# Edge counting in bfloat16, start gates removed from the gather and attention sums, and layer 2's record unpacking moved into its normalization

A Trainium2 kernel in raw Bass, reviewed for correctness before it was run.

## The reference

~~~python
import numpy as np
import jax
import jax.numpy as jnp
def _softmax(x, axis=-1):
    return jax.nn.softmax(x, axis=axis)
def _gelu(x):
    return jax.nn.gelu(x, approximate=True)
def _silu(x):
    return jax.nn.silu(x)
def _sigmoid(x):
    return jax.nn.sigmoid(x)
def _layernorm(x, axis=-1, eps=1e-05):
    m = jnp.mean(x, axis=axis, keepdims=True)
    v = jnp.var(x, axis=axis, keepdims=True)
    return (x - m) / jnp.sqrt(v + eps)
def _scatter_add(tgt, idx, src, axis=0):
    return tgt.at[idx].add(src)
def _segment_sum(src, seg, n):
    return jax.ops.segment_sum(src, seg, n)
kernel_name = 'mk_gnn_preln_d4_gnn_r8_a1b998'
def setup_inputs(seed: int=0):
    np.random.seed(seed)
    _w = jnp.asarray
    def _rec_inputs():
        import jax
        import jax.numpy as jnp
        _gk = jax.random.key(seed)
        x = -0.0002117 + 1 * jax.random.normal(jax.random.fold_in(_gk, 1), (6250, 256), jnp.float32)
        src = jax.random.randint(jax.random.fold_in(_gk, 2), (100000,), 0, 6250, jnp.int32)
        dst = jax.random.randint(jax.random.fold_in(_gk, 3), (100000,), 0, 6250, jnp.int32)
        _o = jnp.argsort(dst, stable=True)
        src = src[_o]
        dst = dst[_o]
        edge_type_11 = jax.random.randint(jax.random.fold_in(_gk, 13), (100000,), 0, 11, jnp.int32)
        edge_type_8 = jax.random.randint(jax.random.fold_in(_gk, 14), (100000,), 0, 8, jnp.int32)
        return (x, src, dst, edge_type_11, edge_type_8)
    x, src, dst, edge_type_11, edge_type_8 = _rec_inputs()
    def _L0_gnn_setup():
        import jax, jax.numpy as jnp
        import numpy as np
        NUM_NODES = 12500
        HIDDEN = 256
        NUM_EDGES = 200000
        def _sage_conv(x, edge_index, w_l, w_r, b):
            src, dst = (edge_index[0], edge_index[1])
            n = x.shape[0]
            nbr_sum = jax.ops.segment_sum(x[src], dst, num_segments=n)
            deg = jax.ops.segment_sum(jnp.ones((src.shape[0],), x.dtype), dst, num_segments=n)
            nbr_mean = nbr_sum / jnp.maximum(deg, 1.0)[:, None]
            return nbr_mean @ w_l.T + x @ w_r.T + b
        key = jax.random.key(seed)
        ks = jax.random.split(key, 8)
        def glorot(k, shape):
            lim = float(np.sqrt(6.0 / (shape[0] + shape[1])))
            return jax.random.uniform(k, shape, jnp.float32, -lim, lim)
        return {'node_features': jax.random.normal(ks[0], (NUM_NODES, HIDDEN), jnp.float32), 'w1_l': glorot(ks[1], (HIDDEN, HIDDEN)), 'w1_r': glorot(ks[2], (HIDDEN, HIDDEN)), 'b1': jnp.zeros((HIDDEN,), jnp.float32), 'w2_l': glorot(ks[3], (HIDDEN, HIDDEN)), 'w2_r': glorot(ks[4], (HIDDEN, HIDDEN)), 'b2': jnp.zeros((HIDDEN,), jnp.float32), 'edge_index': jax.random.randint(ks[5], (2, NUM_EDGES), 0, NUM_NODES, jnp.int64)}
    _L0_gnn_all = _L0_gnn_setup()
    _L0_gnn_in = {k: v for k, v in _L0_gnn_all.items() if k in ('w1_l', 'w1_r', 'b1', 'w2_l', 'w2_r', 'b2')}
    del _L0_gnn_all
    def _L1_gnn_setup():
        import jax, jax.numpy as jnp
        import numpy as np
        N, E, R, H, D = (3750, 37500, 8, 8, 32)
        IN_F = 256
        NEG_SLOPE = 0.2
        key = jax.random.key(seed)
        k = jax.random.split(key, 6)
        x = jax.random.normal(k[0], (N, IN_F), dtype=jnp.float32)
        W = jax.random.normal(k[1], (R, H * D, IN_F), dtype=jnp.float32) * 0.05
        attn_src = jax.random.normal(k[2], (H, D), dtype=jnp.float32) * 0.1
        attn_dst = jax.random.normal(k[3], (H, D), dtype=jnp.float32) * 0.1
        edge_index = jax.random.randint(k[4], (2, E), 0, N, dtype=jnp.int64) if jax.config.read('jax_enable_x64') else jax.random.randint(k[4], (2, E), 0, N, dtype=jnp.int32)
        edge_type = jax.random.randint(k[5], (E,), 0, R, dtype=edge_index.dtype)
        return dict(x=x, W=W, attn_src=attn_src, attn_dst=attn_dst, edge_index=edge_index, edge_type=edge_type)
    _L1_gnn_all = _L1_gnn_setup()
    _L1_gnn_in = {k: v for k, v in _L1_gnn_all.items() if k in ('W', 'attn_src', 'attn_dst')}
    del _L1_gnn_all
    def _L2_gnn_setup():
        import jax, jax.numpy as jnp
        import numpy as np
        N = 12500
        E = 400000
        D_IN = 256
        D_OUT = 256
        NUM_REL = 10
        key = jax.random.key(seed)
        k1, k2, k3, k4, k5, k6 = jax.random.split(key, 6)
        x = jax.random.normal(k1, (N, D_IN), dtype=jnp.float32)
        edge_index = jax.random.randint(k2, (2, E), 0, N, dtype=jnp.int64)
        rel = jax.random.randint(k3, (E,), 0, NUM_REL + 1, dtype=jnp.int64)
        stdv = 1.0 / np.sqrt(D_OUT)
        weight = jax.random.uniform(k4, (D_IN, D_OUT), dtype=jnp.float32, minval=-stdv, maxval=stdv)
        bias = jax.random.uniform(k5, (D_OUT,), dtype=jnp.float32, minval=-stdv, maxval=stdv)
        alpha = jax.random.normal(k6, (NUM_REL + 1, 1), dtype=jnp.float32)
        alpha = alpha.at[0].set(0.0)
        return {'x': x, 'edge_index': edge_index, 'rel': rel, 'weight': weight, 'bias': bias, 'alpha': alpha}
    _L2_gnn_all = _L2_gnn_setup()
    _L2_gnn_in = {k: v for k, v in _L2_gnn_all.items() if k in ('weight', 'bias', 'alpha')}
    del _L2_gnn_all
    def _L3_gnn_setup():
        import jax, jax.numpy as jnp
        import numpy as np
        N_NODES = 12500
        N_EDGES = 200000
        IN_DIM = 256
        HID = 64
        HEADS = 2
        OUT_DIM = 256
        NEG_SLOPE = 0.2
        key = jax.random.key(seed)
        ks = jax.random.split(key, 10)
        feat = jax.random.normal(ks[0], (N_NODES, IN_DIM), dtype=jnp.float32)
        src = jax.random.randint(ks[1], (N_EDGES,), 0, N_NODES)
        dst = jax.random.randint(ks[2], (N_EDGES,), 0, N_NODES)
        W = jax.random.normal(ks[3], (IN_DIM, HEADS * HID), dtype=jnp.float32) * 0.05
        attn_l = jax.random.normal(ks[4], (HEADS, HID), dtype=jnp.float32) * 0.05
        attn_r = jax.random.normal(ks[5], (HEADS, HID), dtype=jnp.float32) * 0.05
        gat_bias = jnp.zeros((HEADS * HID,), dtype=jnp.float32)
        lin_W = jax.random.normal(ks[6], (HEADS * HID, OUT_DIM), dtype=jnp.float32) * 0.05
        lin_b = jnp.zeros((OUT_DIM,), dtype=jnp.float32)
        return {'feat': feat, 'src': src, 'dst': dst, 'W': W, 'attn_l': attn_l, 'attn_r': attn_r, 'gat_bias': gat_bias, 'lin_W': lin_W, 'lin_b': lin_b}
    _L3_gnn_all = _L3_gnn_setup()
    _L3_gnn_in = {k: v for k, v in _L3_gnn_all.items() if k in ('W', 'attn_l', 'attn_r', 'gat_bias', 'lin_W', 'lin_b')}
    del _L3_gnn_all
    return {'x': x, 'src': src, 'dst': dst, 'edge_type_11': edge_type_11, 'edge_type_8': edge_type_8, 'L0_gnn_w1_l': _L0_gnn_in['w1_l'], 'L0_gnn_w1_r': _L0_gnn_in['w1_r'], 'L0_gnn_b1': _L0_gnn_in['b1'], 'L0_gnn_w2_l': _L0_gnn_in['w2_l'], 'L0_gnn_w2_r': _L0_gnn_in['w2_r'], 'L0_gnn_b2': _L0_gnn_in['b2'], 'L1_gnn_W': _L1_gnn_in['W'], 'L1_gnn_attn_src': _L1_gnn_in['attn_src'], 'L1_gnn_attn_dst': _L1_gnn_in['attn_dst'], 'L2_gnn_weight': _L2_gnn_in['weight'], 'L2_gnn_bias': _L2_gnn_in['bias'], 'L2_gnn_alpha': _L2_gnn_in['alpha'], 'L3_gnn_W': _L3_gnn_in['W'], 'L3_gnn_attn_l': _L3_gnn_in['attn_l'], 'L3_gnn_attn_r': _L3_gnn_in['attn_r'], 'L3_gnn_gat_bias': _L3_gnn_in['gat_bias'], 'L3_gnn_lin_W': _L3_gnn_in['lin_W'], 'L3_gnn_lin_b': _L3_gnn_in['lin_b']}
def reference(x, src, dst, edge_type_11, edge_type_8, L0_gnn_w1_l, L0_gnn_w1_r, L0_gnn_b1, L0_gnn_w2_l, L0_gnn_w2_r, L0_gnn_b2, L1_gnn_W, L1_gnn_attn_src, L1_gnn_attn_dst, L2_gnn_weight, L2_gnn_bias, L2_gnn_alpha, L3_gnn_W, L3_gnn_attn_l, L3_gnn_attn_r, L3_gnn_gat_bias, L3_gnn_lin_W, L3_gnn_lin_b):
    import jax
    import jax.numpy as jnp
    def _L0_gnn_ref(node_features, w1_l, w1_r, b1, w2_l, w2_r, b2, edge_index):
        import jax, jax.numpy as jnp
        import numpy as np
        NUM_NODES = 12500
        HIDDEN = 256
        NUM_EDGES = 200000
        def _sage_conv(x, edge_index, w_l, w_r, b):
            src, dst = (edge_index[0], edge_index[1])
            n = x.shape[0]
            nbr_sum = jax.ops.segment_sum(x[src], dst, num_segments=n)
            deg = jax.ops.segment_sum(jnp.ones((src.shape[0],), x.dtype), dst, num_segments=n)
            nbr_mean = nbr_sum / jnp.maximum(deg, 1.0)[:, None]
            return nbr_mean @ w_l.T + x @ w_r.T + b
        h = _sage_conv(node_features, edge_index, w1_l, w1_r, b1)
        h = jax.nn.relu(h)
        out = _sage_conv(h, edge_index, w2_l, w2_r, b2)
        return out
    def _L1_gnn_ref(x, W, attn_src, attn_dst, edge_index, edge_type):
        import jax, jax.numpy as jnp
        import numpy as np
        N, E, R, H, D = (3750, 37500, 8, 8, 32)
        IN_F = 256
        NEG_SLOPE = 0.2
        n = x.shape[0]
        r = W.shape[0]
        h, d = attn_src.shape
        h_all = jnp.einsum('nf,rof->rno', x, W).reshape(r, n, h, d)
        src, dst = (edge_index[0], edge_index[1])
        h_src = h_all[edge_type, src]
        h_dst = h_all[edge_type, dst]
        scores = jnp.einsum('ehd,hd->eh', h_src, attn_src) + jnp.einsum('ehd,hd->eh', h_dst, attn_dst)
        scores = jnp.where(scores > 0, scores, NEG_SLOPE * scores)
        amax = jnp.maximum(jax.ops.segment_max(scores, dst, num_segments=n), 0.0)
        w = jnp.exp(scores - amax[dst])
        denom = jax.ops.segment_sum(w, dst, num_segments=n) + 1e-12
        w = w / denom[dst]
        msg = h_src * w[..., None]
        out = jax.ops.segment_sum(msg, dst, num_segments=n)
        return out.reshape(n, h * d)
    def _L2_gnn_ref(x, edge_index, rel, weight, bias, alpha):
        import jax, jax.numpy as jnp
        import numpy as np
        N = 12500
        E = 400000
        D_IN = 256
        D_OUT = 256
        NUM_REL = 10
        w = alpha[rel, 0]
        support = x @ weight
        row, col = (edge_index[0], edge_index[1])
        out = jax.ops.segment_sum(w[:, None] * support[col], row, num_segments=x.shape[0])
        out = out + jax.ops.segment_sum(w[:, None] * support[row], col, num_segments=x.shape[0])
        return out + bias
    def _L3_gnn_ref(feat, src, dst, W, attn_l, attn_r, gat_bias, lin_W, lin_b):
        import jax, jax.numpy as jnp
        import numpy as np
        N_NODES = 12500
        N_EDGES = 200000
        IN_DIM = 256
        HID = 64
        HEADS = 2
        OUT_DIM = 256
        NEG_SLOPE = 0.2
        N = feat.shape[0]
        H, D = attn_l.shape
        h = (feat @ W).reshape(N, H, D)
        el = jnp.sum(h * attn_l[None], axis=-1)
        er = jnp.sum(h * attn_r[None], axis=-1)
        e = jax.nn.leaky_relu(el[src] + er[dst], NEG_SLOPE)
        m = jax.ops.segment_max(e, dst, num_segments=N)
        ee = jnp.exp(e - m[dst])
        s = jax.ops.segment_sum(ee, dst, num_segments=N)
        alpha = ee / s[dst]
        out = jax.ops.segment_sum(alpha[:, :, None] * h[src], dst, num_segments=N)
        out = out + gat_bias.reshape(1, H, D)
        out = jax.nn.relu(out.reshape(N, H * D))
        return jax.nn.relu(out @ lin_W + lin_b)
    edge_index = jnp.stack([src, dst])
    h = jnp.maximum(_layernorm(x, axis=-1), 0.0)
    x = x + _L0_gnn_ref(h, L0_gnn_w1_l, L0_gnn_w1_r, L0_gnn_b1, L0_gnn_w2_l, L0_gnn_w2_r, L0_gnn_b2, edge_index)
    h = jnp.maximum(_layernorm(x, axis=-1), 0.0)
    x = x + _L1_gnn_ref(h, L1_gnn_W, L1_gnn_attn_src, L1_gnn_attn_dst, edge_index, edge_type_8)
    h = jnp.maximum(_layernorm(x, axis=-1), 0.0)
    x = x + _L2_gnn_ref(h, edge_index, edge_type_11, L2_gnn_weight, L2_gnn_bias, L2_gnn_alpha)
    h = jnp.maximum(_layernorm(x, axis=-1), 0.0)
    x = x + _L3_gnn_ref(h, src, dst, L3_gnn_W, L3_gnn_attn_l, L3_gnn_attn_r, L3_gnn_gat_bias, L3_gnn_lin_W, L3_gnn_lin_b)
    return x
_drawn_inputs = setup_inputs
def setup_inputs(seed=0):
    import zlib
    import numpy as np
    out = dict(_drawn_inputs(seed))
    spreads = {'L0_gnn_b1': (0.0, 0.1),
     'L0_gnn_b2': (0.0, 0.1),
     'L3_gnn_gat_bias': (0.0, 0.8),
     'L3_gnn_lin_b': (0.0, 0.686)}
    factors = {'L1_gnn_attn_src': 2.861,
     'L1_gnn_attn_dst': 3.577,
     'L2_gnn_bias': 8.0,
     'L3_gnn_W': 3.541,
     'L3_gnn_attn_l': 8.0,
     'L3_gnn_attn_r': 8.0,
     'L3_gnn_lin_W': 2.897}
    for name, (base, spread) in spreads.items():
        noise = np.random.default_rng([zlib.crc32(name.encode()), seed]).standard_normal(out[name].shape)
        drawn = base * np.exp(spread * noise) if base else spread * noise
        out[name] = jnp.asarray(drawn.astype(out[name].dtype))
    for name, factor in factors.items():
        out[name] = (out[name] * factor).astype(out[name].dtype)
    return out
~~~

## The kernel before

This version passed the check below.

Parts that the change does not touch are left out, as marked.

~~~python
import math
from contextlib import ExitStack, contextmanager
import concourse.bass as bass
from concourse import mybir
F32 = mybir.dt.float32
BF16 = mybir.dt.bfloat16
I32 = mybir.dt.int32
ALU = mybir.AluOpType
ACT = mybir.ActivationFunctionType
AX_X = mybir.AxisListType.X
P = 128
N, D, E = 6250, 256, 100000
NB = -(-N // P)
NPAD = NB * P
LAST = N - (NB - 1) * P
EC = E // P
EREST = E - EC * P
CE = EC + 1
G = 8
RING = 2 * G
T = -(-(E // P + NB) // RING) * RING
NIT = T // RING
NH = T // G
U = 7
NI = NB // U
# ... lines 26 to 29 left out
BITS = P.bit_length()
ACCW = D + H1
NEG = 1e30
EPS = 1e-5
SCAT_HALVES = ((0, 6), (6, 11))
SG = 11
NSG = EC // SG
class Box:
# ... lines 38 to 46 left out
    def sb(self, name, shape, dt=F32):
        return self.stack.enter_context(self.nc.sbuf_tensor(f"{self.tag}_{name}", shape, dt))
    def ps(self, name, shape, dt=F32):
        return self.stack.enter_context(self.nc.psum_tensor(f"{self.tag}_{name}", shape, dt))
    def sem(self, name):
        self.sems.append(self.nc.alloc_semaphore(f"{self.tag}_{name}"))
        return self.sems[-1]
def setup_constants(nc, box, c):
# ... lines 55 to 62 left out
    with nc.Block() as block:
        @block.gpsimd
        def _(pool):
            pool.iota(c.iota[:, :], pattern=[[1, P]], base=0, channel_multiplier=0,
                      allow_small_or_imprecise_dtypes=True).then_inc(made, 1)
            pool.iota(diff[:, :], pattern=[[1, P]], base=0, channel_multiplier=-1,
                      allow_small_or_imprecise_dtypes=True).then_inc(made, 1)
        @block.vector
        def _(dve):
            nc.vector.memset(c.ones[:, :], 1.0)
            dve.wait_ge(made, 2)
            nc.vector.tensor_scalar(c.ident[:, :], diff[:, :], 0.0, None, ALU.is_equal)
            nc.vector.tensor_scalar(c.identb[:, :], diff[:, :], 0.0, None, ALU.is_equal)
            nc.vector.tensor_scalar(c.below[:, :], diff[:, :], 0.0, None, ALU.is_gt)
            nc.vector.tensor_scalar(c.upto[:, :], diff[:, :], 0.0, None, ALU.is_ge)
def sort_edges(nc, c, ends, t8_d, t11_d, alpha_d, rec_d, pads_d, todo_d, by_dst, by_src,
               x, x_d, h0_d):
    with Box(nc, "so") as box:
        raw = [box.sb(f"end{k}", [P, CE], I32) for k in range(2)]
        t8 = box.sb("t8", [P, CE], I32)
        t11 = box.sb("t11", [P, CE], I32)
        bucket_i = box.sb("bucket_i", [P, CE], I32)
        bucket = box.sb("bucket", [P, CE])
        rec = box.sb("rec", [P, CE, 4], I32)
        todo = box.sb("todo", [P, T, 5], I32)
        spare = box.sb("spare", [P, T], I32)
        pads = box.sb("pads", [P, T, 4], I32)
        onesw = box.sb("onesw", [P, CE], BF16)
        match = box.sb("match", [P, CE])
        run = box.sb("run", [P, CE])
        pos = box.sb("pos", [P, CE])
        posi = box.sb("posi", [P, CE], I32)
        slot_t = box.sb("slot_t", [P, CE], I32)
# ... lines 96 to 129 left out
        with nc.Block() as block:
            @block.sync
            def _(sp):
                sp.wait_ge(filled, 1)
                sources = ((ends[0], raw[0]), (ends[1], raw[1]), (t8_d, t8), (t11_d, t11))
                for d, s in sources:
                    sp.dma_start(s[:, 0:EC], d[0:EC * P].rearrange("(p c) -> p c", p=P)).then_inc(loaded, 16)
                    sp.dma_start(s[0:EREST, EC:CE], d[EC * P:E].rearrange("(p c) -> p c", c=1)).then_inc(loaded, 16)
                sp.dma_start(alpha[:, :], alpha_d.rearrange("r o -> o r").broadcast_to([P, R11])).then_inc(loaded, 16)
                for d in (rec_d, pads_d):
                    sp.dma_start(d.rearrange("(p t) f -> p t f", p=P), pads[:, :, :]).then_inc(padded, 16)
                for src, dst in node_rows(x_d, x):
                    sp.dma_start(dst, src).then_inc(x_loaded, 16)
                sp.wait_ge(todo_ready, 1)
                sp.dma_start(todo_d, todo[:, :, :]).then_inc(todo_stored, 16)
# ... lines 145 to 153 left out
            def _(pool):
                pool.iota(tile_no[:, :], pattern=[[1, T]], base=0, channel_multiplier=0,
                          allow_small_or_imprecise_dtypes=True).then_inc(iota_made, 1)
                pool.iota(spare[:, :], pattern=[[P, T]], base=P * T - EC * P, channel_multiplier=1).then_inc(iota_made, 1)
                pool.wait_ge(padded, 32)
                with nc.gpsimd.Fori(0, NSG) as g:
# ... lines 160 to 183 left out
            def _(pe):
                for k in range(2):
                    pe.wait_ge(counted, k + 1)
                    nc.tensor.matmul(ps_tot[:, :], c.ones[:, :], cnt[:, :], start=True, stop=True)
                    nc.tensor.matmul(ps_low[:, :], c.below[:, :], cnt[:, :], start=True, stop=True)
                    nc.tensor.matmul(ps_nT[:, :], cnt[:, :], c.ones[:, 0:1], start=True, stop=True).then_inc(summed, 1)
                    pe.wait_ge(nt_ready, k + 1)
                    nc.tensor.matmul(ps_end[:, :], c.upto[0:NB, 0:NB], nT[:, :], start=True, stop=True).then_inc(end_summed, 1)
# ... lines 192 to 195 left out
            def _(dve):
# ... lines 197 to 210 left out
                nc.vector.tensor_copy(todo[:, :, 4], spare[:, :])
                dve.wait_ge(loaded, 16 * 9)
                def place(k, records, order):
                    nc.vector.tensor_scalar(bucket_i[:, :], raw[k][:, :], 7, None, ALU.arith_shift_right)
                    nc.vector.tensor_copy(records[:, :, 0], raw[1 - k][:, :])
                    nc.vector.tensor_scalar(records[:, :, 1], raw[k][:, :], P - 1, None, ALU.bitwise_and)
                    nc.vector.tensor_copy(records[:, :, 2], t8[:, :])
                    nc.vector.tensor_copy(records[:, :, 3], t11[:, :])
                    dve.drain()
                    nc.vector.tensor_copy(bucket[:, :], bucket_i[:, :])
                    dve.drain()
                    with nc.vector.Fori(0, NB) as b:
                        nc.vector.tensor_scalar(match[:, :], bucket[:, :], c.iota[:, bass.ds(b, 1)], 0.0,
                                                ALU.is_equal, ALU.add, accum_out=cnt[:, bass.ds(b, 1)])
                        dve.drain()
                    dve.drain().then_inc(counted, 1)
                    dve.wait_ge(summed, k + 1)
                    nc.vector.tensor_scalar(tot_i[:, :], ps_tot[:, :], float(P - 1), None, ALU.add)
                    nc.vector.tensor_scalar(nT_i[:, :], ps_nT[:, :], float(P - 1), None, ALU.add)
                    dve.drain()
                    nc.vector.tensor_scalar(tot_i[:, :], tot_i[:, :], 7, None, ALU.arith_shift_right)
                    nc.vector.tensor_scalar(nT_i[:, :], nT_i[:, :], 7, None, ALU.arith_shift_right)
# ... lines 233 to 312 left out
def statistics(nc, dve, x, stats, mv):
# ... lines 314 to 319 left out
    dve.drain()
def unpack(nc, dve, records, alpha, scratch, out):
    nc.vector.memset(out.local[:, T:T + G], -1.0)
    nc.vector.memset(out.other[:, T:], 0)
# ... lines 324 to 338 left out
def wait_past(eng, sem, count):
    if not isinstance(count, int) or count > 0:
        eng.wait_ge(sem, count)
def hold(engine, sem, count, held):
    engine.wait_ge(sem, count)
    engine.sem_inc(held, 1)
class Order:
    pass
class Consts:
    pass
def gather_sum(nc, tag, c, order, index, table, acc, width, weighted=False, count=False, clear=True, load=()):
    cols = width + (1 if count else 0)
    with Box(nc, tag) as box:
        rows = box.sb("rows", [P, RING, ACCW])
        hot = box.sb("hot", [P, RING, P])
        idx = box.sb("idx", [P, RING], I32)
        part = [box.ps(f"part{k}", [P, 512]) for k in range(4)]
        ready = box.sem("ready")
        staged = box.sem("indices_staged")
        held = box.sem("held")
        landed = [box.sem(f"rows_landed{h}") for h in range(2)]
        hot_made = box.sem("hot_made")
        summed = box.sem("tiles_summed")
        added = box.sem("parts_added")
        got = box.sem("got")
        with nc.Block() as block:
            @block.sync
            def _(sp):
                for src, dst in load:
                    sp.dma_start(dst, src).then_inc(got, 16)
                if load:
                    sp.wait_ge(got, 16 * len(load))
            @block.gpsimd
            def _(pool):
                pool.wait_ge(ready, 1)
                with nc.gpsimd.Fori(0, NIT) as g:
                    for h in range(2):
                        pool.wait_ge(staged, g * 2 + (h + 1))
                        for u in range(h * G, h * G + G):
                            if u % 4 == 0:
                                hold(pool, summed, g * RING + (u + 4), held)
                            pool.indirect_dma_start(
                                out=rows[:, u, 0:width], out_offset=None, in_=table,
                                in_offset=bass.IndirectOffsetOnAxis(ap=idx[:, u:u + 1], axis=0)).then_inc(landed[h], 16)
            @block.scalar
            def _(act):
                with nc.scalar.Fori(0, NIT) as g:
                    for h in range(2):
                        act.wait_ge(summed, g * RING + (h + 1) * G)
                        nc.scalar.copy(idx[:, h * G:h * G + G],
                                       index[:, bass.ds(g * RING + h * G, G)]).then_inc(staged, 1)
            @block.tensor
            def _(pe):
                pe.sem_inc(summed, RING)
                with nc.tensor.Fori(0, NIT) as g:
                    for u in range(RING):
                        if u % G == 0:
                            pe.wait_ge(landed[u // G], g * (16 * G) + 16 * G)
                        pe.wait_ge(hot_made, g * RING + (u + 1))
                        pe.wait_ge(added, g * RING + (u + 1))
                        nc.tensor.matmul(part[u % 4][:, 0:cols], hot[:, u, :], rows[:, u, 0:cols],
                                         start=True, stop=True).then_inc(summed, 1)
            @block.vector
            def _(dve):
                if clear:
                    nc.vector.memset(acc[:, :, :], 0.0)
                if count:
                    nc.vector.memset(rows[:, :, width:width + 1], 1.0)
                dve.drain().then_inc(ready, 1)
                dve.sem_inc(added, 4)
                def one_hots(tile0, h):
                    for u in range(h * G, h * G + G):
                        t = tile0 + (u - h * G)
                        nc.vector.tensor_scalar(hot[:, u, :], c.iota[:, :], order.local[:, bass.ds(t, 1)],
                                                order.weight[:, bass.ds(t, 1)] if weighted else None,
                                                ALU.is_equal, ALU.mult if weighted else ALU.bypass).then_inc(hot_made, 1)
                one_hots(0, 0)
                with nc.vector.Fori(0, NIT) as g:
                    for h in range(2):
                        dve.wait_ge(summed, g * RING + (h + 2) * G)
                        one_hots(g * RING + (h + 1) * G, 1 - h)
                        buckets = buckets_of(nc, mybir.EngineType.DVE, order, g * RING + h * G)
                        for u in range(h * G, h * G + G):
                            dve.wait_ge(summed, g * RING + (RING + u + 1))
                            dve.wait_ge(added, g * RING + (u + 4))
                            a = acc[:, bass.ds(buckets[u % G], 1), 0:cols].rearrange("p o c -> p (o c)")
                            nc.vector.tensor_tensor(a, a, part[u % 4][:, 0:cols], ALU.add).then_inc(added, 1)
def normalize(nc, tag, c, x, h, table_d):
    with Box(nc, tag) as box:
        stats = box.sb("stats", [P, NB, 6])
        mv = box.sb("mv", [P, NB, 2])
        rstd = box.sb("rstd", [P, NB])
        shift = box.sb("shift", [P, NB])
        var_ready, std_ready, scale_ready, made, stored = (
            box.sem(n) for n in ("var_ready", "std_ready", "scale_ready", "made", "stored"))
        with nc.Block() as block:
            @block.vector
            def _(dve):
                statistics(nc, dve, x, stats, mv)
                nc.vector.tensor_scalar(rstd[:, :], mv[:, :, 1], EPS, None, ALU.add)
                dve.drain().then_inc(var_ready, 1)
                dve.wait_ge(std_ready, 1)
                nc.vector.reciprocal(rstd[:, :], rstd[:, :])
                dve.drain()
                nc.vector.scalar_tensor_tensor(out=shift[:, :], in0=mv[:, :, 0], scalar=-1.0, in1=rstd[:, :],
                                               op0=ALU.mult, op1=ALU.mult)
                dve.drain().then_inc(scale_ready, 1)
            @block.scalar
            def _(act):
                act.wait_ge(var_ready, 1)
                nc.scalar.activation(rstd[:, :], rstd[:, :], ACT.Sqrt)
                act.drain().then_inc(std_ready, 1)
                act.wait_ge(scale_ready, 1)
                with nc.scalar.Fori(0, NI) as i:
                    for u in range(U):
                        b = i * U + u
                        nc.scalar.activation(h[:, bass.ds(b, 1), 0:D].rearrange("p o d -> p (o d)"),
                                             x[:, bass.ds(b, 1), :].rearrange("p o d -> p (o d)"),
                                             ACT.Relu, bias=shift[:, bass.ds(b, 1)],
                                             scale=rstd[:, bass.ds(b, 1)]).then_inc(made, 1)
            @block.sync
            def _(sp):
                if table_d is not None:
                    table = table_d.rearrange("(b p) d -> p b d", p=P)
                    for i in range(NI):
                        sp.wait_ge(made, (i + 1) * U)
                        sp.dma_start(table[:, i * U:(i + 1) * U, :], h[:, i * U:(i + 1) * U, :]).then_inc(stored, 16)
                    sp.wait_ge(stored, 16 * NI)
def transpose_weights(nc, tag, c, pairs, raw=None):
    with Box(nc, tag) as box:
        raw = raw or [box.sb(f"raw{k}", [P, w_d.shape[0] // P, w_d.shape[1]]) for k, (w_d, _) in enumerate(pairs)]
        turned = [box.ps(f"turned{k}", [P, 512]) for k in range(2)]
        loaded, turns, copied = box.sem("loaded"), box.sem("turned"), box.sem("copied")
        blocks = [(raw[k][:, oc, fc * P:(fc + 1) * P], wT[:, fc, oc * P:(oc + 1) * P])
                  for k, (w_d, wT) in enumerate(pairs)
                  for fc in range(w_d.shape[1] // P) for oc in range(w_d.shape[0] // P)]
        with nc.Block() as block:
            @block.sync
            def _(sp):
                for k, (w_d, _) in enumerate(pairs):
                    sp.dma_start(raw[k][:, :, :], w_d.rearrange("(c p) f -> p c f", p=P)).then_inc(loaded, 16)
            @block.tensor
            def _(pe):
                pe.wait_ge(loaded, 16 * len(pairs))
                for n, (src, _) in enumerate(blocks):
                    if n >= 2:
                        pe.wait_ge(copied, n - 1)
                    nc.tensor.transpose(turned[n % 2][:, 0:P], src, c.ident[:, :]).then_inc(turns, 1)
            @block.vector
            def _(dve):
                for n, (_, dst) in enumerate(blocks):
                    dve.wait_ge(turns, n + 1)
                    nc.vector.tensor_copy(dst, turned[n % 2][:, 0:P]).then_inc(copied, 1)
def project(nc, tag, c, sources, weights, cols, finish, before=None, load=None, store=()):
    chunks = sum(n for _, n, _ in sources)
    with Box(nc, tag) as box:
# ... lines 495 to 500 left out
        with nc.Block() as block:
            @block.sync
            def _(sp):
                for dst, src in load or []:
                    sp.dma_start(dst, src).then_inc(got, 16)
                stores = 0
                for i in range(NI if store else 0):
# ... lines 508 to 510 left out
                if stores:
                    sp.wait_ge(stored, 16 * stores)
            @block.scalar
            def _(act):
                act.wait_ge(ready, 1)
                with nc.scalar.Fori(0, NI) as i:
                    for u in range(U):
# ... lines 518 to 520 left out
                        for k, (src, n, scale) in enumerate(sources):
                            a = src[:, bass.ds(b, 1), 0:n * P].rearrange("p o d -> p (o d)")
                            last = nc.scalar.activation(stage[:, u % 4, at:at + n * P], a, ACT.Copy,
                                                        scale=1.0 if scale is None else scale[:, bass.ds(b, 1)])
                            last.then_inc(staged, 1)
                            at += n * P
            @block.tensor
            def _(pe):
                def turn(b, u):
                    pe.wait_ge(staged, b * len(sources) + len(sources))
                    pe.wait_ge(copied, b + (U if u == 0 else U - 1))
                    for k in range(chunks):
# ... lines 533 to 822 left out
def attention_sum(nc, tag, c, order, index, table, width, H, score, top, acc, x):
    cols = width + H
    with Box(nc, tag) as box:
        room = x[:, :, :].rearrange("p b d -> p (b d)")
        rows = room[:, 0:4 * G * ACCW].rearrange("p (u c) -> p u c", c=ACCW)
        hot = room[:, 4 * G * ACCW:4 * G * (ACCW + P)].rearrange("p (u n) -> p u n", n=P)
        hotT = box.sb("hotT", [P, G, P], BF16)
        near = box.sb("near", [P, G, H])
        below = box.sb("below", [P, 2, G, H])
        idx = box.sb("idx", [P, 4, G], I32)
        ps_hot = box.ps("ps_hot", [P, G, P])
        ps_top = box.ps("ps_top", [P, 512])
        part = [box.ps(f"part{k}", [P, 512]) for k in range(4)]
        names = ("ready", "held", "staged", "hot_made", "hot_turned", "hot_copied", "top_spread", "lowered", "weighed",
                 "messages", "summed", "added")
        (ready, held, staged, hot_made, hot_turned, hot_copied, top_spread, lowered, weighed, messages, summed,
         added) = (box.sem(n) for n in names)
        landed = [box.sem(f"landed{h}") for h in range(4)]
        with nc.Block() as block:
            @block.gpsimd
            def _(pool):
                pool.wait_ge(ready, 1)
                def gather(g, hh):
                    k = g * 4 + hh
                    pool.wait_ge(staged, k + 1)
                    for u in range(G):
                        if u % 4 == 0:
                            hold(pool, summed, k * G + (u + 4), held)
                        pool.indirect_dma_start(
                            out=rows[:, hh * G + u, 0:width], out_offset=None, in_=table,
                            in_offset=bass.IndirectOffsetOnAxis(ap=idx[:, hh, u:u + 1], axis=0)).then_inc(landed[hh], 16)
                each_half(nc.gpsimd, gather)
            @block.scalar
            def _(act):
                act.wait_ge(ready, 1)
                def stage_indices(k, slot):
                    nc.scalar.copy(idx[:, slot, :], index[:, bass.ds(k * G, G)]).then_inc(staged, 1)
                def weigh(k, slot):
                    act.wait_ge(hot_turned, k + 1)
                    wait_past(act, top_spread, k)
                    nc.scalar.copy(hotT[:, :, :], ps_hot[:, :, :]).then_inc(hot_copied, 1)
                    act.wait_ge(lowered, k + 1)
                    act.wait_ge(summed, k * G + G)
                    nc.scalar.activation(rows[:, slot * G:slot * G + G, width:cols], below[:, slot % 2, :, :],
                                         ACT.Exp).then_inc(weighed, 1)
                for k in range(3):
                    stage_indices(k, k)
                weigh(0, 0)
                weigh(1, 1)
                def step(g, hh):
                    k = g * 4 + hh
                    if there(k + 3):
                        wait_past(act, messages, k * 2)
                        stage_indices(k + 3, (hh + 3) % 4)
                    if there(k + 2):
                        weigh(k + 2, (hh + 2) % 4)
                each_half(nc.scalar, step)
            @block.tensor
            def _(pe):
                pe.wait_ge(ready, 1)
                pe.sem_inc(summed, 4 * G)
                def turn_hots(k, slot):
                    pe.wait_ge(hot_made, k + 1)
                    wait_past(pe, hot_copied, k)
                    for u in range(G):
                        last = nc.tensor.transpose(ps_hot[:, u, :], hot[:, slot * G + u, :], c.ident[:, :])
                    last.then_inc(hot_turned, 1)
                def spread(k):
                    buckets = buckets_of(nc, mybir.EngineType.PE, order, k * G)
                    pe.wait_ge(hot_copied, k + 1)
                    wait_past(pe, lowered, k)
                    for u in range(G):
                        last = nc.tensor.matmul(ps_top[:, u * 3 * H:(u + 1) * 3 * H], hotT[:, u, :],
                                                flat(top[:, bass.ds(buckets[u], 1), :]), start=True, stop=True)
                    last.then_inc(top_spread, 1)
                for k in range(2):
                    turn_hots(k, k)
                    spread(k)
                def step(g, hh):
# ... lines 902 to 904 left out
                    for u in range(G):
                        if u % 4 == 0:
                            pe.wait_ge(messages, k * 2 + (u // 4 + 1))
                        pe.wait_ge(added, k * G + (u + 1))
                        nc.tensor.matmul(part[u % 4][:, 0:cols], hot[:, hh * G + u, :], rows[:, hh * G + u, 0:cols],
                                         start=True, stop=True).then_inc(summed, 1)
                    if there(k + 2):
                        spread(k + 2)
                each_half(nc.tensor, step)
            @block.vector
            def _(dve):
                nc.vector.memset(acc[:, :, :], 0.0)
                dve.sem_inc(added, 4)
                dve.drain().then_inc(ready, 1)
                def one_hots(k, slot):
                    nc.vector.tensor_tensor(
                        hot[:, slot * G:slot * G + G, :], c.iota[:, :].rearrange("p (o n) -> p o n", o=1).broadcast_to([P, G, P]),
                        order.local[:, bass.ds(k * G, G)].rearrange("p (u o) -> p u o", o=1).broadcast_to([P, G, P]),
                        ALU.is_equal).then_inc(hot_made, 1)
                def lower(k, h):
                    dve.wait_ge(top_spread, k + 1)
                    nc.vector.reduce_sum(near[:, :, :], ps_top[:, 0:G * 3 * H].rearrange("p (u a h) -> p u h a", u=G, a=3), AX_X)
                    dve.drain()
                    nc.vector.tensor_tensor(below[:, h, :, :], score[:, bass.ds(k * G, G), :], near[:, :, :], ALU.subtract)
                    dve.drain()
                    nc.vector.tensor_scalar(below[:, h, :, :], below[:, h, :, :], 0.0, None, ALU.min).then_inc(lowered, 1)
                def weigh_rows(k, slot, u0, landed_at):
                    dve.wait_ge(landed[slot], landed_at)
                    dve.wait_ge(weighed, k + 1)
                    u = slot * G + u0
                    m = rows[:, u:u + 4, 0:width].rearrange("p u (h d) -> p u h d", h=H)
                    w = rows[:, u:u + 4, width:cols].rearrange("p u (h o) -> p u h o", o=1)
                    nc.vector.tensor_tensor(m, m, w.broadcast_to([P, 4, H, width // H]), ALU.mult).then_inc(messages, 1)
                for k in range(3):
                    one_hots(k, k)
# ... lines 940 to 943 left out
                def step(g, hh):
                    k = g * 4 + hh
                    buckets = buckets_of(nc, mybir.EngineType.DVE, order, k * G)
                    def add(u0):
                        for u in range(u0, u0 + 4):
                            dve.wait_ge(summed, k * G + (4 * G + u + 1))
                            dve.wait_ge(added, k * G + (u + 4))
                            a = acc[:, bass.ds(buckets[u], 1), 0:cols].rearrange("p o c -> p (o c)")
# ... lines 952 to 961 left out
def split_top(nc, tag, top, parts, rest):
# ... lines 963 to 970 left out
    on_vector(nc, tag, [], body)
def store_buckets(sp, src, dst_d, b0, b1, stored):
    full = min(b1, dst_d.shape[0] // P)
    sp.dma_start(dst_d[b0 * P:full * P, :].rearrange("(b p) d -> p b d", p=P), src[:, b0:full, :]).then_inc(stored, 16)
    if full < b1:
        sp.dma_start(dst_d[full * P:, :], src[0:LAST, full, :]).then_inc(stored, 16)
    return 1 + (full < b1)
def store_nodes(nc, tag, src, dst_d):
    with Box(nc, tag) as box:
        stored = box.sem("stored")
# ... lines 981 to 1063 left out
def relation_tables(nc, tag, c, h, wT, scoreT, rows_d, src_scores, dst_scores):
    RH = R8 * H1
    with Box(nc, tag) as box:
# ... lines 1067 to 1074 left out
        with nc.Block() as block:
# ... lines 1076 to 1130 left out
            def _(dve):
# ... lines 1132 to 1134 left out
                dve.sem_inc(slots_free, 2)
                dve.drain().then_inc(ready, 1)
                def copy_turned(b, u):
                    dve.wait_ge(turns, b + 1)
                    nc.vector.tensor_copy(turned_sb[:, u % 4, :], turned[u % 2][:, 0:D]).then_inc(copied, 1)
                with nc.vector.Fori(0, NI) as i:
                    copy_turned(i * U, 0)
                    for u in range(U):
# ... lines 1143 to 1153 left out
                        dve.drain().then_inc(made_v, 1)
def on_vector(nc, tag, loads, body):
    with Box(nc, tag) as box:
        loaded = box.sem("loaded")
        with nc.Block() as block:
            @block.sync
            def _(sp):
                for dst, src in loads:
                    sp.dma_start(dst, src).then_inc(loaded, 16)
            @block.vector
            def _(dve):
                if loads:
                    dve.wait_ge(loaded, 16 * len(loads))
                body(dve)
def row_bias(d, n):
# ... lines 1169 to 1171 left out
def layer1(nc, c, a, x, acc, order):
    rows_d = nc.dram_tensor("l1_rows", [NPAD, R8 * D], F32).ap()
    src_d = nc.dram_tensor("l1_src", [NPAD, R8 * H1], F32).ap()
    with Box(nc, "l1") as box:
        dst_scores = box.sb("dst_scores", [P, NB, R8 * H1])
        with Box(nc, "l1t") as b:
            wT = b.sb("wT", [P, 2, R8 * D])
            scoreT = b.sb("scoreT", [P, 2, 2 * R8 * H1])
            src_scores = b.sb("src_scores", [P, NB, R8 * H1])
            raw = acc[:, 0:2 * R8, 0:D]
            transpose_weights(nc, "l1x", c, [(a["L1_gnn_W"].rearrange("r o f -> (r o) f"), wT)], [raw])
            fold_attention(nc, "l1f", c,
                           [[[raw[:, 2 * r + k, fc * P:(fc + 1) * P] for k in range(2)] for r in range(R8)] for fc in range(2)],
                           (a["L1_gnn_attn_src"], a["L1_gnn_attn_dst"]), H1, D1,
                           scoreT[:, :, :].rearrange("p k (s r h) -> p k s r h", s=2, r=R8))
            normalize(nc, "n1", c, x, acc, None)
            relation_tables(nc, "l1p", c, acc, wT, scoreT, rows_d, src_scores, dst_scores)
            store_nodes(nc, "l1s", src_scores, src_d)
        score = box.sb("score", [P, T + G, H1])
        top = box.sb("top", [P, NB, H1])
        on_vector(nc, "l1z", [], lambda dve: nc.vector.memset(top[:, :, :], 0.0))
        attention_max(nc, "l1m", c, order, order.rel_other, src_d.rearrange("n (r h) -> (n r) h", r=R8), H1, R8,
                      dst_scores, score, top, x, c.x_d, later=(c.todo_d, c.rec_src_d))
        parts, rest = box.sb("parts", [P, NB, 3 * H1], BF16), box.sb("rest", [P, NB, H1])
        split_top(nc, "l1b", top, parts[:, :, :].rearrange("p b (a h) -> p b a h", a=3), rest)
# ... lines 1197 to 1207 left out
            dve.drain()
            nc.vector.tensor_tensor(x[:, :, :], x[:, :, :], acc[:, :, 0:D], ALU.add)
        on_vector(nc, "l1d", [(x[:, :, :], c.x_d.rearrange("(b p) d -> p b d", p=P))], divide)
def layer2(nc, c, a, x, acc, by_dst, by_src):
    support_d = nc.dram_tensor("support", [NPAD, D], F32).ap()
    with Box(nc, "l2u") as box:
        records = box.sb("records", [P, T, 4], I32)
        scratch = box.sb("scratch", [P, T])
        alpha = box.sb("alpha", [P, R11])
        on_vector(nc, "l2u", [(records[:, :, :], c.rec_src_d[0:P * T, :].rearrange("(p t) f -> p t f", p=P)),
                              (alpha[:, :], a["L2_gnn_alpha"].rearrange("r o -> o r").broadcast_to([P, R11]))],
                  lambda dve: unpack(nc, dve, records, alpha, scratch, by_src))
    with Box(nc, "l2") as box:
        w = box.sb("w", [P, 2, D])
        bias = box.sb("bias", [P, D])
        normalize(nc, "n2", c, x, acc, None)
        project(nc, "l2p", c, [(acc, 2, None)], [w[:, 0, :], w[:, 1, :]], D,
                lambda dve, b, ps: nc.vector.tensor_scalar(flat(acc[:, bass.ds(b, 1), 0:D]), ps, 1.0, None, ALU.mult),
                load=[(w[:, :, :], a["L2_gnn_weight"].rearrange("(c p) o -> p c o", p=P)),
                      (bias[:, :], row_bias(a["L2_gnn_bias"], D))],
                store=[(acc[:, :, 0:D], support_d)])
        gather_sum(nc, "l2d", c, by_dst, by_dst.other, support_d, acc, D, weighted=True)
        gather_sum(nc, "l2r", c, by_src, by_src.other, support_d, acc, D, weighted=True, clear=False)
        def add(dve):
            nc.vector.tensor_tensor(acc[:, :, 0:D], acc[:, :, 0:D], over_nodes(bias[:, :], D), ALU.add)
# ... lines 1233 to 1235 left out
def layer3(nc, c, a, x, acc, order, out_d):
    rows_d = nc.dram_tensor("l3_rows", [NPAD, F3], F32).ap()
    src_d = nc.dram_tensor("l3_src", [NPAD, H3], F32).ap()
    with Box(nc, "l3") as box:
# ... lines 1240 to 1250 left out
        transpose_weights(nc, "l3x", c, [(w_d, wT)])
        fold_attention(nc, "l3f", c, [[[wT[:, 0, fc * P:(fc + 1) * P]]] for fc in range(2)],
                       (a["L3_gnn_attn_l"], a["L3_gnn_attn_r"]), H3, D3, folded)
        def prepare(dve):
            nc.vector.tensor_copy(w[:, :, F3:], folded[:, :, :, :, :].rearrange("p k s r h -> p k (s r h)"))
            nc.vector.memset(top[:, :, :], -NEG)
        on_vector(nc, "l3w", [(w[:, :, 0:F3], w_d.rearrange("(c p) o -> p c o", p=P)),
                              (lin[:, :], a["L3_gnn_lin_W"]), (lin_b[:, :], row_bias(a["L3_gnn_lin_b"], D)),
                              (gat_b[:, :], row_bias(a["L3_gnn_gat_bias"], F3))], prepare)
        normalize(nc, "n3", c, x, acc, None)
        cols = F3 + 2 * H3
        project(nc, "l3p", c, [(acc, 2, None)], [w[:, 0, :], w[:, 1, :]], cols,
                lambda dve, b, ps: nc.vector.tensor_scalar(flat(acc[:, bass.ds(b, 1), 0:cols]), ps, 1.0, None, ALU.mult),
                store=[(acc[:, :, 0:F3], rows_d), (acc[:, :, F3:F3 + H3], src_d)])
        on_vector(nc, "l3c", [], lambda dve: nc.vector.tensor_copy(dst_scores[:, :, :], acc[:, :, F3 + H3:cols]))
        attention_max(nc, "l3m", c, order, order.other, src_d, H3, 1, dst_scores, score, top, x, c.x_d)
        parts, rest = box.sb("parts", [P, NB, 3 * H3], BF16), box.sb("rest", [P, NB, H3])
        split_top(nc, "l3b", top, parts[:, :, :].rearrange("p b (a h) -> p b a h", a=3), rest)
        attention_sum(nc, "l3a", c, order, order.other, rows_d, F3, H3, score, parts, acc, x)
# ... lines 1270 to 1291 left out
def build(nc, a, out_d, layers=4):
    c = Consts()
    c.x_d = nc.dram_tensor("x_parked", [NPAD, D], F32).ap()
    with Box(nc, "k") as top:
# ... lines 1296 to 1307 left out
        rec_dst_d = nc.dram_tensor("rec_dst", [P * T, 4], I32).ap()
        c.rec_src_d = nc.dram_tensor("rec_src", [P * T + (T - EC) * P, 4], I32).ap()
        h0_d = nc.dram_tensor("h0", [NPAD, D], F32).ap()
        h1_d = nc.dram_tensor("h1", [NPAD, D], F32).ap()
        x = top.sb("x", [P, NB, D])
        c.todo_d = nc.dram_tensor("todo", [P, T, 5], I32).ap()
# ... lines 1314 to 1333 left out
_INS = ['x', 'src', 'dst', 'edge_type_11', 'edge_type_8', 'L0_gnn_w1_l', 'L0_gnn_w1_r', 'L0_gnn_b1', 'L0_gnn_w2_l',
        'L0_gnn_w2_r', 'L0_gnn_b2', 'L1_gnn_W', 'L1_gnn_attn_src', 'L1_gnn_attn_dst', 'L2_gnn_weight', 'L2_gnn_bias',
        'L2_gnn_alpha', 'L3_gnn_W', 'L3_gnn_attn_l', 'L3_gnn_attn_r', 'L3_gnn_gat_bias', 'L3_gnn_lin_W', 'L3_gnn_lin_b']
_OUTS = [((N, D), 'float32')]
LAYERS = 4
def kernel(**inputs):
# ... lines 1340 to 1345 left out
    for name in _INS:
        a = _np.ascontiguousarray(inputs[name])
        arrays[f"in_{name}_dram"] = a
        args[name] = nc.dram_tensor(f"in_{name}_dram", a.shape, _mybir.dt.from_np(a.dtype), kind="ExternalInput").ap()
    out = nc.dram_tensor("out_0_dram", _OUTS[0][0], _mybir.dt.from_np(_np.dtype(_OUTS[0][1])), kind="ExternalOutput").ap()
# ... lines 1351 to 1354 left out
~~~

## The change

The change shortens several serial stretches. The per-bucket edge count reads a bfloat16 copy of the bucket numbers and writes a bfloat16 match, while the count itself still goes to `cnt`. The `ready` gates go away, so that index staging and row gathers start while the vector engine is still clearing `acc`. Layer 2's normalization now also loads the source-ordered records and unpacks them on the vector engine while the scalar engine applies the scaling; the unused table store in `normalize` is dropped.

~~~diff
--- before.py
+++ after.py
@@ -82,8 +82,10 @@
         t8 = box.sb("t8", [P, CE], I32)
         t11 = box.sb("t11", [P, CE], I32)
         bucket_i = box.sb("bucket_i", [P, CE], I32)
         bucket = box.sb("bucket", [P, CE])
+        bucketb = box.sb("bucketb", [P, CE], BF16)
+        matchb = box.sb("matchb", [P, CE], BF16)
         rec = box.sb("rec", [P, CE, 4], I32)
         todo = box.sb("todo", [P, T, 5], I32)
         spare = box.sb("spare", [P, T], I32)
         pads = box.sb("pads", [P, T, 4], I32)
@@ -217,11 +219,12 @@
                     nc.vector.tensor_copy(records[:, :, 2], t8[:, :])
                     nc.vector.tensor_copy(records[:, :, 3], t11[:, :])
                     dve.drain()
                     nc.vector.tensor_copy(bucket[:, :], bucket_i[:, :])
+                    nc.vector.tensor_copy(bucketb[:, :], bucket_i[:, :])
                     dve.drain()
                     with nc.vector.Fori(0, NB) as b:
-                        nc.vector.tensor_scalar(match[:, :], bucket[:, :], c.iota[:, bass.ds(b, 1)], 0.0,
+                        nc.vector.tensor_scalar(matchb[:, :], bucketb[:, :], c.iota[:, bass.ds(b, 1)], 0.0,
                                                 ALU.is_equal, ALU.add, accum_out=cnt[:, bass.ds(b, 1)])
                         dve.drain()
                     dve.drain().then_inc(counted, 1)
                     dve.wait_ge(summed, k + 1)
@@ -352,9 +355,8 @@
         rows = box.sb("rows", [P, RING, ACCW])
         hot = box.sb("hot", [P, RING, P])
         idx = box.sb("idx", [P, RING], I32)
         part = [box.ps(f"part{k}", [P, 512]) for k in range(4)]
-        ready = box.sem("ready")
         staged = box.sem("indices_staged")
         held = box.sem("held")
         landed = [box.sem(f"rows_landed{h}") for h in range(2)]
         hot_made = box.sem("hot_made")
@@ -369,9 +371,8 @@
                 if load:
                     sp.wait_ge(got, 16 * len(load))
             @block.gpsimd
             def _(pool):
-                pool.wait_ge(ready, 1)
                 with nc.gpsimd.Fori(0, NIT) as g:
                     for h in range(2):
                         pool.wait_ge(staged, g * 2 + (h + 1))
                         for u in range(h * G, h * G + G):
@@ -403,9 +404,9 @@
                 if clear:
                     nc.vector.memset(acc[:, :, :], 0.0)
                 if count:
                     nc.vector.memset(rows[:, :, width:width + 1], 1.0)
-                dve.drain().then_inc(ready, 1)
+                dve.drain()
                 dve.sem_inc(added, 4)
                 def one_hots(tile0, h):
                     for u in range(h * G, h * G + G):
                         t = tile0 + (u - h * G)
@@ -422,16 +423,16 @@
                             dve.wait_ge(summed, g * RING + (RING + u + 1))
                             dve.wait_ge(added, g * RING + (u + 4))
                             a = acc[:, bass.ds(buckets[u % G], 1), 0:cols].rearrange("p o c -> p (o c)")
                             nc.vector.tensor_tensor(a, a, part[u % 4][:, 0:cols], ALU.add).then_inc(added, 1)
-def normalize(nc, tag, c, x, h, table_d):
+def normalize(nc, tag, c, x, h, load=(), meanwhile=None):
     with Box(nc, tag) as box:
         stats = box.sb("stats", [P, NB, 6])
         mv = box.sb("mv", [P, NB, 2])
         rstd = box.sb("rstd", [P, NB])
         shift = box.sb("shift", [P, NB])
-        var_ready, std_ready, scale_ready, made, stored = (
-            box.sem(n) for n in ("var_ready", "std_ready", "scale_ready", "made", "stored"))
+        var_ready, std_ready, scale_ready, loaded = (
+            box.sem(n) for n in ("var_ready", "std_ready", "scale_ready", "loaded"))
         with nc.Block() as block:
             @block.vector
             def _(dve):
                 statistics(nc, dve, x, stats, mv)
@@ -442,8 +443,11 @@
                 dve.drain()
                 nc.vector.scalar_tensor_tensor(out=shift[:, :], in0=mv[:, :, 0], scalar=-1.0, in1=rstd[:, :],
                                                op0=ALU.mult, op1=ALU.mult)
                 dve.drain().then_inc(scale_ready, 1)
+                if meanwhile:
+                    dve.wait_ge(loaded, 16 * len(load))
+                    meanwhile(dve)
             @block.scalar
             def _(act):
                 act.wait_ge(var_ready, 1)
                 nc.scalar.activation(rstd[:, :], rstd[:, :], ACT.Sqrt)
@@ -454,17 +458,13 @@
                         b = i * U + u
                         nc.scalar.activation(h[:, bass.ds(b, 1), 0:D].rearrange("p o d -> p (o d)"),
                                              x[:, bass.ds(b, 1), :].rearrange("p o d -> p (o d)"),
                                              ACT.Relu, bias=shift[:, bass.ds(b, 1)],
-                                             scale=rstd[:, bass.ds(b, 1)]).then_inc(made, 1)
+                                             scale=rstd[:, bass.ds(b, 1)])
             @block.sync
             def _(sp):
-                if table_d is not None:
-                    table = table_d.rearrange("(b p) d -> p b d", p=P)
-                    for i in range(NI):
-                        sp.wait_ge(made, (i + 1) * U)
-                        sp.dma_start(table[:, i * U:(i + 1) * U, :], h[:, i * U:(i + 1) * U, :]).then_inc(stored, 16)
-                    sp.wait_ge(stored, 16 * NI)
+                for dst, src in load:
+                    sp.dma_start(dst, src).then_inc(loaded, 16)
 def transpose_weights(nc, tag, c, pairs, raw=None):
     with Box(nc, tag) as box:
         raw = raw or [box.sb(f"raw{k}", [P, w_d.shape[0] // P, w_d.shape[1]]) for k, (w_d, _) in enumerate(pairs)]
         turned = [box.ps(f"turned{k}", [P, 512]) for k in range(2)]
@@ -832,17 +832,16 @@
         idx = box.sb("idx", [P, 4, G], I32)
         ps_hot = box.ps("ps_hot", [P, G, P])
         ps_top = box.ps("ps_top", [P, 512])
         part = [box.ps(f"part{k}", [P, 512]) for k in range(4)]
-        names = ("ready", "held", "staged", "hot_made", "hot_turned", "hot_copied", "top_spread", "lowered", "weighed",
+        names = ("held", "staged", "hot_made", "hot_turned", "hot_copied", "top_spread", "lowered", "weighed",
                  "messages", "summed", "added")
-        (ready, held, staged, hot_made, hot_turned, hot_copied, top_spread, lowered, weighed, messages, summed,
+        (held, staged, hot_made, hot_turned, hot_copied, top_spread, lowered, weighed, messages, summed,
          added) = (box.sem(n) for n in names)
         landed = [box.sem(f"landed{h}") for h in range(4)]
         with nc.Block() as block:
             @block.gpsimd
             def _(pool):
-                pool.wait_ge(ready, 1)
                 def gather(g, hh):
                     k = g * 4 + hh
                     pool.wait_ge(staged, k + 1)
                     for u in range(G):
@@ -853,9 +852,8 @@
                             in_offset=bass.IndirectOffsetOnAxis(ap=idx[:, hh, u:u + 1], axis=0)).then_inc(landed[hh], 16)
                 each_half(nc.gpsimd, gather)
             @block.scalar
             def _(act):
-                act.wait_ge(ready, 1)
                 def stage_indices(k, slot):
                     nc.scalar.copy(idx[:, slot, :], index[:, bass.ds(k * G, G)]).then_inc(staged, 1)
                 def weigh(k, slot):
                     act.wait_ge(hot_turned, k + 1)
@@ -878,9 +876,8 @@
                         weigh(k + 2, (hh + 2) % 4)
                 each_half(nc.scalar, step)
             @block.tensor
             def _(pe):
-                pe.wait_ge(ready, 1)
                 pe.sem_inc(summed, 4 * G)
                 def turn_hots(k, slot):
                     pe.wait_ge(hot_made, k + 1)
                     wait_past(pe, hot_copied, k)
@@ -914,9 +911,9 @@
             @block.vector
             def _(dve):
                 nc.vector.memset(acc[:, :, :], 0.0)
                 dve.sem_inc(added, 4)
-                dve.drain().then_inc(ready, 1)
+                dve.drain()
                 def one_hots(k, slot):
                     nc.vector.tensor_tensor(
                         hot[:, slot * G:slot * G + G, :], c.iota[:, :].rearrange("p (o n) -> p o n", o=1).broadcast_to([P, G, P]),
                         order.local[:, bass.ds(k * G, G)].rearrange("p (u o) -> p u o", o=1).broadcast_to([P, G, P]),
@@ -1183,9 +1180,9 @@
             fold_attention(nc, "l1f", c,
                            [[[raw[:, 2 * r + k, fc * P:(fc + 1) * P] for k in range(2)] for r in range(R8)] for fc in range(2)],
                            (a["L1_gnn_attn_src"], a["L1_gnn_attn_dst"]), H1, D1,
                            scoreT[:, :, :].rearrange("p k (s r h) -> p k s r h", s=2, r=R8))
-            normalize(nc, "n1", c, x, acc, None)
+            normalize(nc, "n1", c, x, acc)
             relation_tables(nc, "l1p", c, acc, wT, scoreT, rows_d, src_scores, dst_scores)
             store_nodes(nc, "l1s", src_scores, src_d)
         score = box.sb("score", [P, T + G, H1])
         top = box.sb("top", [P, NB, H1])
@@ -1213,15 +1210,15 @@
     with Box(nc, "l2u") as box:
         records = box.sb("records", [P, T, 4], I32)
         scratch = box.sb("scratch", [P, T])
         alpha = box.sb("alpha", [P, R11])
-        on_vector(nc, "l2u", [(records[:, :, :], c.rec_src_d[0:P * T, :].rearrange("(p t) f -> p t f", p=P)),
-                              (alpha[:, :], a["L2_gnn_alpha"].rearrange("r o -> o r").broadcast_to([P, R11]))],
-                  lambda dve: unpack(nc, dve, records, alpha, scratch, by_src))
+        normalize(nc, "n2", c, x, acc,
+                  load=[(records[:, :, :], c.rec_src_d[0:P * T, :].rearrange("(p t) f -> p t f", p=P)),
+                        (alpha[:, :], a["L2_gnn_alpha"].rearrange("r o -> o r").broadcast_to([P, R11]))],
+                  meanwhile=lambda dve: unpack(nc, dve, records, alpha, scratch, by_src))
     with Box(nc, "l2") as box:
         w = box.sb("w", [P, 2, D])
         bias = box.sb("bias", [P, D])
-        normalize(nc, "n2", c, x, acc, None)
         project(nc, "l2p", c, [(acc, 2, None)], [w[:, 0, :], w[:, 1, :]], D,
                 lambda dve, b, ps: nc.vector.tensor_scalar(flat(acc[:, bass.ds(b, 1), 0:D]), ps, 1.0, None, ALU.mult),
                 load=[(w[:, :, :], a["L2_gnn_weight"].rearrange("(c p) o -> p c o", p=P)),
                       (bias[:, :], row_bias(a["L2_gnn_bias"], D))],
@@ -1256,9 +1253,9 @@
             nc.vector.memset(top[:, :, :], -NEG)
         on_vector(nc, "l3w", [(w[:, :, 0:F3], w_d.rearrange("(c p) o -> p c o", p=P)),
                               (lin[:, :], a["L3_gnn_lin_W"]), (lin_b[:, :], row_bias(a["L3_gnn_lin_b"], D)),
                               (gat_b[:, :], row_bias(a["L3_gnn_gat_bias"], F3))], prepare)
-        normalize(nc, "n3", c, x, acc, None)
+        normalize(nc, "n3", c, x, acc)
         cols = F3 + 2 * H3
         project(nc, "l3p", c, [(acc, 2, None)], [w[:, 0, :], w[:, 1, :]], cols,
                 lambda dve, b, ps: nc.vector.tensor_scalar(flat(acc[:, bass.ds(b, 1), 0:cols]), ps, 1.0, None, ALU.mult),
                 store=[(acc[:, :, 0:F3], rows_d), (acc[:, :, F3:F3 + H3], src_d)])
~~~

## The check

The check is the build for the chip, then a run in the instruction-level simulator with its race detector on. The run must end, and the outputs must be finite and agree with the reference within bounds. The ways it can end:

A. it passes
B. a data race: two accesses to the same memory (SBUF, PSUM or DRAM) that nothing orders, a PSUM bank conflict among them
C. a semaphore race: a wait that different increments can meet, or an increment or clear that is not ordered with a wait and can change what the wait sees
D. deadlock or hang: instructions wait on each other for ever, whether the build finds the cycle, the simulator stops, or the run times out
E. NaN or inf turns up in an output or on the way
F. wrong values: finite, but they differ from the reference by more than the check allows
G. a read of memory that was never written or still holds another tile's data, or an access out of bounds
H. the build refuses the kernel: no space, an operand or instruction that the hardware rules do not allow, or a check of the builder such as low-precision accumulation
I. the chip stops the program with an error

## The review, before the run

**`gather_sum` without `ready`.** This gate ordered the vector engine's memsets before the row gathers.
- `acc` is touched only by the vector engine: the memset, `dve.drain()`, then `tensor_tensor(a, a, part...)`. Safe.
- The count column `rows[:, :, width:width + 1]` is now unordered with the gathers into `rows[:, u, 0:width]`, but the bytes are disjoint. A detector that used bounding ranges would object. However, the passing version already had such a pair in `attention_sum`: the Exp into `rows[..., width:cols]` runs unordered with gathers into `0:width` of the same slot.
- The PE reads the column through `rows[:, u, 0:cols]`. The old path ran memset, `ready`, gather, `landed`, PE. The remaining path is memset, drain, one-hot `.then_inc(hot_made, 1)`, then `pe.wait_ge(hot_made, g * RING + (u + 1))`. It is sufficient.
- The pool still waits `staged` before reading `idx`. `summed` starts at 16, so the first 16 slots are free and each later one needs its earlier matmul. These counts are unchanged.

**`attention_sum` without `ready`.**
- `rows` and `hot` lie in the storage of `x`, whose parking and other uses belong to earlier blocks. `ready` came from a memset of `acc` in this same block, so it never protected those uses.
- First waits: the scalar engine stages three index slots, then waits `hot_turned`. The PE waits `hot_made`. The pool waits `staged` and `summed`, which starts at 32 for 32 slots.
- `added` starts at 4 for four `part` banks, and the first matmul also waits `messages`. No engine but the vector engine touches `acc`. There is no cycle.
- Eleven names unpack into eleven variables.
- Starting at once after a block boundary is not new. In the old `gather_sum` the PE and the scalar engine already did so.

**`normalize` with `load` and `meanwhile`.**
- Two DMAs add 32 to `loaded`, and the vector engine waits `16 * len(load)` = 32 before `unpack`.
- `unpack` is handed `records`, `alpha`, `scratch` and `by_src`. The scalar engine meanwhile reads `x`, `rstd` and `shift` and writes `acc`. Only reads of `rstd` and `shift` remain after `scale_ready`.
- The wait for `loaded` comes after `scale_ready` is raised, so no circular wait arises.
- Dropping `made` removes no ordering for these callers. All passed `None`, so nobody waited on it. The block exit publishes `h`, as it already does for the undrained copy in `l3c`.
- `n1` and `n3` pass no load, so the sync body is empty, as before.
- All three visible calls were updated. A hidden caller still passing a table would break.

**Layer 2 space.** Records take 13,312 bytes per partition, scratch 3,328, and the normalization buffers about 2,000. That is below the roughly 25 KB that `gather_sum` takes later.

**Bfloat16 counting.**
- Real bucket numbers run 0 to 48 and are exact. Negative or large fillers still match nothing, and a filler bucket of 49 is exact too.
- The destination edges are sorted, so one partition may count up to 781 in one bucket. Bfloat16 could not hold that exactly. The sum goes to `accum_out=cnt`, which must be fp32, since the old exact counts and its matmul with the fp32 constants depend on it. The Trainium skill's VectorE page gives fp32 internal compute; only the 0/1 match output is narrowed.
- `bucketb` is written after a drain and another drain precedes the loop. Each trip drains before `matchb` is overwritten.
- The fp32 `bucket` is still produced, and `match` stays allocated for code out of view.
- The two buffers add 3,128 bytes per partition. The visible sort buffers total about 82 KB and `x` adds 50 KB. Orders of roughly 30 KB should still fit in about 208 KB.

**Least trust.** The bfloat16 output with an accumulator is the weakest place: a builder precision rule or an accumulation in bfloat16 would break it. The unseen part of the sort allocation comes next.

A 86%, B 4%, C 1%, D 1%, E 1%, F 2%, G 1%, H 4%, I 0%.

Forecast: A.

## The result

The version passed the check.

## Why

No earlier try and no run with a part left out is shown. The result is one pass of the whole change, and the reasons below are read from the code.

**Count column in `gather_sum`.** The vector engine sets `rows[:, :, width:width + 1]` to 1.0 while the pool may already be gathering into `rows[:, u, 0:width]`. The bytes are disjoint.
- The PE reads both through `rows[:, u, 0:cols]`, and two waits cover the two writers. `landed` covers the gather. `pe.wait_ge(hot_made, g * RING + (u + 1))` covers the memset, because the first one-hot follows the remaining `dve.drain()`.
- Moving `one_hots(0, 0)` above the memset and drain would take that cover away. What would be left is the PE's wait on `added`, whose first credits come from `dve.sem_inc(added, 4)`, after the drain.

**Slots in both sums.** The old gate did not guard reuse of a slot; `summed` does.
- In `gather_sum` it starts at 16 for 16 slots. The first reuse waits for 20, which needs the first four matmuls.
- In `attention_sum` it starts at 32 for 32 slots, and the last group of the first pass waits for exactly 3·8 + 8 = 32. A start of 36 there would let the first reuse's wait on `summed`, for 36, pass before any row was summed.
- `added` starts at 4 for four `part` banks in both.

**`acc`.** In the lines shown of these two blocks only the vector engine touches it: memset, drain, then the adds. Deleting the whole drain line instead of only its `.then_inc(ready, 1)` would have left the first add after the memset without a drain of its own.

**Scalar engine and PE without the gate in `attention_sum`.** The scalar engine stages three index slots and then waits `hot_turned`. The PE waits `hot_made`. Neither needs `acc`.

**`normalize` with unpacking.** Two DMAs bring `loaded` to 32, and the vector engine waits `16 * len(load)` = 32.
- That wait stands after `dve.drain().then_inc(scale_ready, 1)`, so the scalar engine is already released.
- Before `scale_ready`, `unpack` would merely have delayed the scaling. After it, the scalar engine writes `acc`, while `unpack`, most of whose body is left out, is handed `records`, `alpha`, `scratch` and `by_src`.
- Nothing waited on `made` for the callers that passed `None`.
- The old `l2u` block no longer stands between `l1d`, whose last add writes `x`, and the statistics that read it. The block boundary orders them, as it already did for `l3c` and `attention_max`.

**Bfloat16 count.** Bucket numbers 0 to 48 and a 0/1 match are exact in bfloat16.
- A count may reach about 781 in one partition, and bfloat16 holds every integer only up to 256. So the sum must not pass through bfloat16.
- It goes to `accum_out=cnt`, and the build accepted the bfloat16 output beside it. Had the build taken `cnt` in the new dtype as well, counts above 256 could have been rounded and the edge placement shifted.

**Not settled.** The declaration of `cnt` is in lines left out. The pass is consistent with an fp32 count but does not isolate it. The use of `match` in those lines, the exact SBUF margin in the sort and the gain in time are also not shown.

## On a chip

The Trainium skill's VectorE page gives fp32 compute inside the engine, so, if `cnt` is fp32, exact counts with a bfloat16 match are expected on a chip; whether the narrower operands save time is not run. The start-gate removal rests on the code's semaphores and block boundaries: gathers now land beside a memset of the adjoining column, and no chip run shows that overlap.

## The review in hindsight

The review was right. The deciding step was to ask, for each reader of a gated buffer, which wait remained: it replaced the path through `ready` with "memset, drain, one-hot `.then_inc(hot_made, 1)`". It also noticed that `attention_sum` already ran an Exp beside gathers into the same slots. That precedent closed the suspicion of a race over neighbouring bytes.

It named the bfloat16 output with an accumulator as the least trusted place, and it separated the range of the match (0 or 1) from the range of the count (up to 781). Its statement that `cnt` must be fp32 was an inference from the old version, and was offered as one.

One small omission: it did not mention that layer 2's statistics now follow `l1d` without the old `l2u` block between. The block-exit argument it used for `h` covers that case too.

## What to carry to other kernels

When a start gate is removed, list every buffer written before it and find, for each reader or overlapping writer on another engine, a later semaphore that the writer raises on a compute instruction behind that write or after its drain. Check separately that slot reuse was never the gate's job, by comparing the starting credits with the slot count and with the counts that the reuse waits ask for. When an operand is narrowed to bfloat16, judge the streamed values and the accumulated sum separately: 0/1 matches fit, but a count above 256 needs a wider accumulator.
